# A change to a kernel

A Trainium2 kernel in raw Bass. Each change is traced through the code before it is run; then its result is given, and at the end why.

## The inputs

From the reference program:

~~~python
kernel_name = 'mk_decoder_preln_d2_seqx_r8_7bdd04'
~~~

The reference program's inputs, by name, type and shape:

~~~text
x: float32 [2, 512, 128]
ctx_1024: float32 [2, 154, 128]
L0_attn_w_qkv: float32 [3072, 128]
L0_attn_w_out: float32 [128, 1024]
L0_xattn_Wq: float32 [128, 128]
L0_xattn_bq: float32 [128]
L0_xattn_Wk: float32 [128, 128]
L0_xattn_bk: float32 [128]
L0_xattn_Wv: float32 [128, 128]
L0_xattn_bv: float32 [128]
L0_xattn_Wo: float32 [128, 128]
L0_xattn_bo: float32 [128]
L0_ffn_w_gate: float32 [352, 128]
L0_ffn_w_up: float32 [352, 128]
L0_ffn_w_down: float32 [128, 352]
L1_attn_Wq: float32 [6, 128, 128]
L1_attn_bq: float32 [6, 128]
L1_attn_Wk: float32 [6, 128, 128]
L1_attn_bk: float32 [6, 128]
L1_attn_Wv: float32 [6, 128, 128]
L1_attn_bv: float32 [6, 128]
L1_attn_Wo: float32 [6, 128, 128]
L1_attn_bo: float32 [6, 128]
L1_attn_omega: float32 [6, 8, 8]
L1_attn_g1: float32 [6, 128]
L1_attn_be1: float32 [6, 128]
L1_attn_W1: float32 [6, 128, 512]
L1_attn_bf1: float32 [6, 512]
L1_attn_W2: float32 [6, 512, 128]
L1_attn_bf2: float32 [6, 128]
L1_attn_g2: float32 [6, 128]
L1_attn_be2: float32 [6, 128]
L1_xattn_Wq: float32 [128, 128]
L1_xattn_bq: float32 [128]
L1_xattn_Wk: float32 [128, 128]
L1_xattn_bk: float32 [128]
L1_xattn_Wv: float32 [128, 128]
L1_xattn_bv: float32 [128]
L1_xattn_Wo: float32 [128, 128]
L1_xattn_bo: float32 [128]
L1_ffn_Wqkv: float32 [6, 128, 3072]
L1_ffn_q_scale: float32 [6, 64]
L1_ffn_k_scale: float32 [6, 64]
L1_ffn_Wo: float32 [6, 1024, 128]
L1_ffn_ln_g: float32 [6, 128]
L1_ffn_ln_b: float32 [6, 128]
L1_ffn_W1: float32 [6, 128, 682]
L1_ffn_b1: float32 [6, 682]
L1_ffn_W2: float32 [6, 341, 128]
L1_ffn_b2: float32 [6, 128]
~~~

## The kernel

This version passes the check below. Parts that the changes do not touch are left out, as marked.

~~~python
import math
from contextlib import ExitStack, contextmanager
import concourse.bass as bass
from concourse import mybir
F32 = mybir.dt.float32
BF16 = mybir.dt.bfloat16
ALU = mybir.AluOpType
ACT = mybir.ActivationFunctionType
AX = mybir.AxisListType.X
B, T, C = 2, 512, 128
N = B * T
NT = T // 128
S = 154
SH = S // 2
H, D = 16, 64
NP = H // 2
WIN = 32
INNER = H * D
# ... lines 19 to 21 left out
HS, DS = 16, 8
# ... lines 23 to 26 left out
NEG = -1e30
STAGE = 6
LAST = 'ABCDEF'[STAGE - 1]
class Signal:
    every = []
    def __init__(self, book, name, sem):
        self.book = book.setdefault(name, {"key": {}, "per": {}})
        self.sem, self.name, self.n = sem, name, 0
        self.loop = None
        Signal.every.append(self)
    def mark(self, key=None):
        self.n += 1
        if key is not None:
            self.book["key"][key] = (Loop.now, self.n)
        return self.sem, 1
    def value(self, loop, n):
        if loop is None:
            return n
        per = self.book["per"].get(loop, 0)
        if Loop.now == loop:
            return Loop.reg * per + n if per else n
        return n + (LAYERS - 1) * per
    def at(self, key):
        loop, n = self.book["key"].get(key, (None, 1))
        return self.sem, self.value(loop, n)
# ... lines 52 to 54 left out
def layers(eng, name, trips=LAYERS):
    before = {s: s.n for s in Signal.every}
    with eng.Fori(0, trips) as reg:
# ... lines 58 to 60 left out
        if s.n != n:
            s.book["per"][name] = s.n - n
            s.n = n + trips * (s.n - n)
# ... lines 64 to 69 stand in the diff
        def sg(name):
            return Signal(book, name, c.enter_context(nc.semaphore(name)))
        def raw(name):
            return c.enter_context(nc.semaphore(name))
        ps = c.enter_context(nc.psum_tensor("ps", [128, 8, 512], F32))
        x = sb("x", [128, N])
# ... lines 76 to 82 stand in the diff
        sq = sb("sq", [128, B, T])
        rs = sb("rs", [128, B, T])
        xn = sb("xn", [128, B, T])
        big = sb("big", [128, 38000])
# ... lines 87 to 100 left out
        full = [sg(f"full{k}") for k in range(8)]
        free = [sg(f"free{k}") for k in range(8)]
        taken = [Signal(book, f"taken{k}", None) for k in range(8)]
        dve_step, act_step, pool_step = sg("dve_step"), sg("act_step"), sg("pool_step")
        const_in, stored = raw("const_in"), raw("stored")
        centred, squared, rooted, normed = sg("centred"), sg("squared"), sg("rooted"), sg("normed")
        x_new = sg("x_new")
        S_ = {}
        def take(pe, *banks):
            for k in banks:
                t = taken[k]
                per = t.book["per"].get(Loop.now, 0) if Loop.now else 0
                v = (Loop.reg * per + t.n) if per else t.n
                if t.n > 0:
                    pe.wait_ge(free[k].sem, v)
                t.mark()
# ... lines 117 to 122 stand in the diff
            if center:
                take(pe, bank)
                pe.matmul(ps[:, bank, :], mean_m[:, :], src, start=True, stop=True).then_inc(*full[bank].mark((key, b, "mean")))
            pe.wait_ge(*squared.at((key, b)))
            take(pe, bank)
            pe.matmul(ps[:, bank, :], mean_m[:, :], sq[:, b, :], start=True, stop=True).then_inc(*full[bank].mark((key, b, "var")))
        def norm_dve(dve, key, b, bank, src, center=True, out_=None):
            if center:
                dve.wait_ge(*full[bank].at((key, b, "mean")))
                dve.tensor_tensor(xc[:, b, :], src, ps[:, bank, :], ALU.subtract).then_inc(*centred.mark((key, b)))
                dve.wait_ge(*centred.at((key, b)))
            dve.wait_ge(*rooted.at((key, b)))
            dve.tensor_tensor(xn[:, b, :] if out_ is None else out_, xc[:, b, :] if center else src, rs[:, b, :],
                              ALU.mult).then_inc(*normed.mark((key, b)))
        def norm_act(act, key, b, bank, src, eps, center=True, wait=()):
            if center:
                act.wait_ge(*centred.at((key, b)))
                act.sem_inc(free[bank].mark()[0], 1)
                act.activation(sq[:, b, :], xc[:, b, :], ACT.Square).then_inc(*squared.mark((key, b)))
            else:
                for w in wait:
                    act.wait_ge(*w)
                act.activation(sq[:, b, :], src, ACT.Square).then_inc(*squared.mark((key, b)))
            act.wait_ge(*full[bank].at((key, b, "var")))
            step(act, act_step, act.activation(rs[:, b, :], ps[:, bank, :], ACT.Ln, bias=eps5[:, eps:eps + 1]))
            act.sem_inc(free[bank].mark()[0], 1)
            act.activation(rs[:, b, :], rs[:, b, :], ACT.Exp, scale=-0.5).then_inc(*rooted.mark((key, b)))
        ar = Area()
        Wqkv = ar(5, INNER)
        Wo = ar(NP, C)
        QT = ar(NP, T)
        KT = ar(NP, T)
        V = ar(NT, INNER)
# ... lines 156 to 169 stand in the diff
        b1 = ar(6)
# ... lines 171 to 250 stand in the diff
                    last = pe.matmul(ps[:, 6, :], Wo[:, p, :], OT[:, p, :], start=p == 0, stop=p == NP - 1)
# ... lines 252 to 404 stand in the diff
            else:
                pe.wait_ge(*shifted.at(("F1", b)))
        cols = lambda b: slice(T * b, T * b + T)
        fix = sb("fix", [128, 3100])
        fat = [0]
        def keep(*dims):
# ... lines 411 to 413 left out
            assert fat[0] <= 3100, fat[0]
# ... lines 415 to 437 left out
        PE_ = a2(HS, S)
# ... lines 439 to 452 left out
        qb = a2(3, 88)
        eg = a2(2, I0)
        q_ready, k_ready, vv_ready = sg("q_ready"), sg("k_ready"), sg("vv_ready")
# ... lines 456 to 464 stand in the diff
            pe.matmul(ps[:, 0, :], w[:, 0, :], xn[:, b, :], start=True, stop=True).then_inc(*full[0].mark((key, b, "q")))
            take(pe, 1)
            pe.matmul(ps[:, 1, 0:S], w[:, 1, :], ctxT[:, b, :], start=True, stop=True).then_inc(*full[1].mark((key, b, "k")))
            take(pe, 2)
            for hf in range(2):
                last = pe.matmul(ps[0:SH, 2, 128 * hf:128 * hf + 128], ctxT[:, b, SH * hf:SH * hf + SH], w[:, 2, :],
                                 start=True, stop=True)
            last.then_inc(*full[2].mark((key, b, "v")))
        def qkv_act(act, key, b, bias):
            act.wait_ge(*full[0].at((key, b, "q")))
            act.activation(qt, ps[:, 0, :], ACT.Identity, bias=bias[:, 0:1]).then_inc(*q_ready.mark((key, b)))
            read(act, 0, q_ready, (key, b))
            act.wait_ge(*full[1].at((key, b, "k")))
            act.activation(kt, ps[:, 1, 0:S], ACT.Identity, bias=bias[:, 1:2]).then_inc(*k_ready.mark((key, b)))
            read(act, 1, k_ready, (key, b))
            act.wait_ge(*full[2].at((key, b, "v")))
            src = ps[0:SH, 2, 0:256].rearrange("p (a c) -> p a c", a=2)
            if key == "B":
                ins = act.activation(vt[0:SH, :, :], src, ACT.Copy)
            else:
                src = ps[0:SH, 2, 0:256].rearrange("p (a d) -> p a d", d=DS)
                ins = act.activation(vt1.rearrange("p a (h d) -> p (a h) d", d=9)[0:SH, :, 0:DS], src, ACT.Copy)
            ins.then_inc(*vv_ready.mark((key, b)))
            read(act, 2, vv_ready, (key, b))
        def out_pe(pe, key, b, w, src, wait):
            pe.wait_ge(*wait)
            take(pe, 3)
            pe.matmul(ps[:, 3, :], w, src, start=True, stop=True).then_inc(*full[3].mark((key, b, "y")))
        def out_dve(dve, key, b, bias, bank=3):
            dve.wait_ge(*full[bank].at((key, b, "y")))
            dve.scalar_tensor_tensor(x[:, cols(b)], ps[:, bank, :], bias, x[:, cols(b)], ALU.add, ALU.add)\
                .then_inc(*x_new.mark((key, b)))
            read(dve, bank, x_new, (key, b))
        def b_pe(pe):
            for b in range(B):
                norm_pe(pe, "B1", b, b, x[:, cols(b)], wait=(x_new.at(("A", b)),))
# ... lines 501 to 527 left out
        def b_act(act):
            for b in range(B):
                norm_act(act, "B1", b, b, None, 0)
            for b in range(B):
                qkv_act(act, "B", b, Bb)
                for t in range(NT + 1):
# ... lines 534 to 537 left out
                    if t > 0:
# ... lines 539 to 541 left out
                        act.activation(pt2[0:SH, u % 2, 0:256], ps[0:SH, k, 0:256], ACT.Copy).then_inc(*b_turn.mark((b, u)))
                        read(act, k, b_turn, (b, u))
                act.wait_ge(*full[2].at(("B", b, "o")))
                act.activation(ctxo, ps[:, 2, :], ACT.Identity, bias=Bb[:, 2:3]).then_inc(*b_ctx.mark(("B", b)))
                read(act, 2, b_ctx, ("B", b))
        def b_dve(dve):
            for b in range(B):
                norm_dve(dve, "B1", b, b, x[:, cols(b)])
            for b in range(B):
                for t in range(NT + 1):
                    if t < NT:
# ... lines 553 to 558 left out
                        for r in range(TOPK // 8):
                            src = sc_[:, i, :] if r == 0 else rem[:, i, :]
# ... lines 561 to 747 left out
        def e_act(act):
            for b in range(B):
                norm_act(act, "E1", b, b, None, 0)
            for b in range(B):
                qkv_act(act, "E", b, Eb)
                for t in range(NT):
                    for h in range(HS):
# ... lines 755 to 758 left out
                        ins = act.activation(PE_[:, h, :], ps[:, k, S * j:S * j + S], ACT.Exp, bias=mx[:, 1, h:h + 1], scale=DS ** -0.5)
# ... lines 760 to 833 left out
        def d_pe_layer(pe, L):
            pe.wait_ge(d_loaded, L * (16 * 7) + 16 * 7)
            pe.wait_ge(*d_om.at("om"))
            for b in range(B):
# ... lines 838 to 855 left out
                for ch in range(3):
                    take(pe, ch)
                    sl = slice(128 * ch, 128 * ch + 128)
# ... lines 859 to 869 left out
                for ch in range(NT):
                    sl = slice(128 * ch, 128 * ch + 128)
# ... lines 872 to 972 left out
        def d_dve_layer(dve, L):
# ... lines 974 to 977 left out
            for b in range(B):
                dve.wait_ge(*d_om.at("om"))
                dve.sem_inc(d_in.mark(b)[0], 1)
                for ch in range(3):
                    k = 3 + ch
                    dve.wait_ge(*full[k].at(("D", b, "st", ch)))
                    ins = dve.tensor_tensor(st[:, ch, :], ps[:, k, 0:144], own, ALU.mult)
                    if ch > 0:
                        step(dve, dve_step, ins)
                        ins = dve.tensor_tensor(st[:, ch, :], st[:, ch - 1, :], st[:, ch, :], ALU.add)
# ... lines 988 to 1029 left out
                dve.tensor_tensor(x[:, cols(b)], x[:, cols(b)], o[:, cols(b)], ALU.add).then_inc(*x_new.mark(("D", b)))
# ... lines 1031 to 1049 left out
        def f_pe_layer(pe, L):
# ... lines 1051 to 1055 left out
            for b in range(B):
                pe.wait_ge(*affine.at(("F", b)))
                for i, (c0, m) in enumerate(DIC):
                    for j in range(2):
                        k = 2 * i + j
                        take(pe, k)
                        pe.matmul(ps[0:m, k, :], W1[:, DI * j + c0:DI * j + c0 + m], xn[:, b, :], start=True, stop=True)\
                            .then_inc(*full[k].mark(("F", b, "f", k)))
# ... lines 1064 to 1067 left out
                last.then_inc(*full[6].mark(("F", b, "f2")))
        def f_pe(pe):
            for b in range(B):
                norm_pe(pe, "F0", b, b, x[:, cols(b)], wait=(x_new.at(("E", b)),))
# ... lines 1072 to 1074 left out
        def f_act_layer(act, L):
# ... lines 1076 to 1078 left out
            for b in range(B):
                act.wait_ge(*normed.at(("F1", b)))
                act.activation(xn[:, b, :], xn[:, b, :], ACT.Identity, bias=lng[:, 1:2], scale=lng[:, 0:1]).then_inc(*affine.mark(("F", b)))
            for b in range(B):
                for i, (c0, m) in enumerate(DIC):
                    k = 2 * i + 1
                    act.wait_ge(*full[k].at(("F", b, "f", k)))
                    if b == 1:
                        act.wait_ge(*f_mul.at((0, i)))
                    act.activation(fg[0:m, i, :], ps[0:m, k, :], ACT.Gelu, bias=b1[0:m, 3 + i:4 + i]).then_inc(*gg.mark((b, i)))
# ... lines 1089 to 1101 left out
        def f_dve_layer(dve, L):
            dve.wait_ge(fa_loaded, L * 48 + 48)
            for j in range(4):
                ins = dve.tensor_scalar(tab[:, j, :], tab0[:, j, :], scl[:, j:j + 1], None, ALU.mult)
# ... lines 1106 to 1109 left out
            for b in range(B):
                dve.wait_ge(*x_new.at(("F", b)))
# ... lines 1112 to 1116 left out
            for b in range(B):
                for i, (c0, m) in enumerate(DIC):
                    k = 2 * i
                    dve.wait_ge(*full[k].at(("F", b, "f", k)))
                    dve.wait_ge(*gg.at((b, i)))
                    if b == 1:
                        dve.wait_ge(*full[6].at(("F", 0, "f2")))
# ... lines 1124 to 1126 left out
                dve.wait_ge(*full[6].at(("F", b, "f2")))
                dve.scalar_tensor_tensor(x[:, cols(b)], ps[:, 6, :], lng[:, 2:3], x[:, cols(b)], ALU.add, ALU.add).then_inc(*x_new.mark(("Ff", b)))
                read(dve, 6, x_new, ("Ff", b))
            dve.sem_inc(f_used.mark("layer")[0], 1)
        def f_dve(dve):
            step(dve, dve_step, dve.memset(xsh[:, :, :], 0.0))
            step(dve, dve_step, dve.memset(P, 0.0))
            for b in range(B):
                norm_dve(dve, "F0", b, b, x[:, cols(b)])
                dve.tensor_copy(aside[:, b, :], x[:, cols(b)]).then_inc(*x_new.mark(("aside", b)))
                dve.wait_ge(*x_new.at(("aside", b)))
                dve.wait_ge(*normed.at(("F0", b)))
                dve.tensor_copy(x[:, cols(b)], xn[:, b, :]).then_inc(*x_new.mark(("F0", b)))
                dve.wait_ge(*x_new.at(("F0", b)))
            dve.wait_ge(f_const, 48)
            with layers(dve, "F") as L:
                f_dve_layer(dve, L)
            for b in range(B):
                dve.wait_ge(*x_new.at(("Ff", b)))
# ... lines 1146 to 1152 stand in the diff
        def ff_weights(sp, l):
            for dst, name in ((W1, "F_w1"), (W2.rearrange("p a b -> p (a b)"), "F_w2"), (b1, "F_b1"), (lng[:, 0:2], "F_ln"), (lng[:, 2:3], "F_b2")):
                sp.dma_start(dst, A[name][bass.ds(l * 128, 128), :]).then_inc(ff_loaded, 16)
        def f_sp(sp):
            sp.wait_ge(*x_new.at(("E", 1)))
            for dst, name in ((tab0, "tabF"), (seg, "seg"), (spread, "spread")):
                sp.dma_start(dst, A[name]).then_inc(f_const, 16)
            fa_weights(sp, 0)
            ff_weights(sp, 0)
            with layers(sp, "F", LAYERS - 1) as L:
                sp.wait_ge(*x_new.at(("F", 1)))
# ... lines 1164 to 1167 left out
        def load(eng, dst, src, sem):
            eng.dma_start(dst, src).then_inc(sem, 16)
        n_const = 18 * 16
        @block.sync
        def _(sp):
# ... lines 1173 to 1182 left out
            sp.wait_ge(*x_new.at((LAST if STAGE < 6 else "F_end", 1)))
# ... lines 1184 to 1186 left out
        def _(pe):
# ... lines 1188 to 1204 left out
        def _(act):
# ... lines 1206 to 1224 left out
        def _(dve):
# ... lines 1226 to 1231 left out
            attn_dve(dve, "A", False)
# ... lines 1233 to 1238 left out
            if STAGE >= 5:
                e_dve(dve)
            if STAGE >= 6:
# ... lines 1242 to 1248 stand in the diff
def swapped(w):
    w = w.reshape(*w.shape[:-1], H, 2, D // 2)
    return w[..., ::-1, :].reshape(*w.shape[:-3], INNER)
# ... lines 1252 to 1255 left out
def more(a, f, np):
# ... lines 1257 to 1263 left out
    for j, n in enumerate(("gate", "up")):
        for ch in range(3):
            part = f("L0_ffn_w_" + n)[128 * ch:128 * ch + 128]
# ... lines 1267 to 1289 left out
    a["F_wo"] = rows(g("Wo").reshape(L, NP, 128, C).transpose(0, 2, 1, 3).reshape(L, 128, NP * C))
    sw = lambda v: np.concatenate([v[:, D // 2:], v[:, :D // 2]], 1)
# ... lines 1292 to 1294 left out
    def parts(v):
        z = np.zeros((L, 3 * 128, v.shape[2]), np.float32)
        z[:, :DI] = v
        return z.reshape(L, 3, 128, -1).transpose(0, 2, 1, 3)
    a["F_w2"] = rows(parts(g("W2")).reshape(L, 128, 3 * C))
# ... lines 1300 to 1311 stand in the diff
    import concourse.bacc as bacc
    from concourse.bass_utils import run_bass_kernel_spmd as run
    f = lambda name: np.asarray(inp[name])
    a = {}
    a["x"] = f("x").reshape(N, C).T
    a["mean_m"] = np.full((128, 128), 1 / 128, np.float32)
    a["ident"] = np.eye(128, dtype=np.float32)
# ... lines 1319 to 1325 stand in the diff
    a["eps5"] = e
    half = np.arange(0, D, 2, dtype=np.float32)
    freqs = np.arange(T, dtype=np.float32)[:, None] * (1.0 / 10000.0 ** (half / D)).astype(np.float32)[None, :]
    cos, sin = np.cos(freqs).T, np.sin(freqs).T
    cos2 = np.concatenate([cos] * 4, 0)
    sin2 = np.concatenate([-sin, sin] * 2, 0)
    a["tab0"] = np.stack([cos2, sin2, cos2, sin2], 1).astype(np.float32)
    base = (half + 0.4 * D) / (1.4 * D)
    power = (np.arange(T, dtype=np.float32) - T // 2) / (WIN // 2)
    sc = (base[:, None] ** power[None, :]).astype(np.float32)
    sc = np.concatenate([sc] * 4, 0)
# ... lines 1337 to 1342 left out
    for turn in range(2):
        nc = bacc.Bacc("TRN2", target_bir_lowering=False, num_devices=1)
        A = {k: nc.dram_tensor(f"in_{k}", v.shape, mybir.dt.from_np(v.dtype), kind="ExternalInput").ap() for k, v in a.items()}
# ... lines 1346 to 1349 left out
~~~

## The check

Each version is built for the chip and then run in the instruction-level simulator with its race detector on. The run must end, and the outputs must be finite and agree with the reference within bounds. A version can fail by a data race, a semaphore race, a deadlock, NaN or inf, wrong values, a read of memory that it has not written, or a refusal by the build. The simulator fills memory that was never written with NaN and refuses most reads of bytes that still belong to an earlier tile. The race detector takes semaphore waits and drains, with what follows from them, as order. Queue order serves between TensorE's matmuls and transposes, except in the row-tile case below; on another engine it does not order a compute instruction's write after an earlier compute instruction's read, whatever the distance. It also counts as data races, when nothing orders them, two engines on one PSUM bank and 32-partition quadrant, reads included; two matmuls from different row tiles of one tiling mode into one bank and quadrant; and two Pool instructions in which different Q7 cores both read or both write the same 16 partitions, the cores being counted from each operand's start partition. A wait on an engine's compute instruction covers its earlier compute instructions. Most reads of SBUF or PSUM bytes last written under another tensor's name are refused, padding included.

## Change 1, to the kernel above

~~~diff
--- before.py
+++ after.py
@@ -64,6 +64,7 @@
     Loop.now = None
 def build(nc, A, out, book, stage=99):
     Signal.every = []
+    nc.disable_value_cache = True
     with ExitStack() as c:
         def sb(name, shape, dt=F32):
             return c.enter_context(nc.sbuf_tensor(name, shape, dt))
@@ -76,7 +77,7 @@
         mean_m = sb("mean_m", [128, 128])
         ident = sb("ident", [128, 128])
         identb = sb("identb", [128, 128], BF16)
-        band = sb("band", [128, 160], BF16)
+        band = sb("band", [128, 480], BF16)
         ones = sb("ones", [1, 128])
         eps5 = sb("eps5", [128, 4])
         xc = sb("xc", [128, B, T])
@@ -117,6 +118,9 @@
         def step(eng, sgn, ins, extra=None):
             ins.then_inc(*sgn.mark(("step", sgn.n)))
             eng.wait_ge(*sgn.at(("step", sgn.n - 1)))
+        def read(eng, bank, sgn, key):
+            eng.wait_ge(*sgn.at(key))
+            eng.sem_inc(free[bank].mark()[0], 1)
         def norm_pe(pe, key, b, bank, src, wait=(), center=True):
             for w in wait:
                 pe.wait_ge(*w)
@@ -156,14 +160,15 @@
         OT = ar(NP, T)
         tab0 = ar(4, T)
         tab = ar(4, T)
-        P = ar(2, 2, 256)
-        PT = ar(2, 2, 256)
+        P = ar(3, 4, 256)
+        PT = ar(2, 4, 128)
+        PTb = ar(2, 4, 32)
+        knr = ar(2, T)
         tmp = ar(4, T)
         sqh = ar(4, T)
-        rk = ar(T)
         rq = ar(NT, H)
-        seg = ar(NP, H)
-        spread = ar(NP, 128)
+        seg = ar(2)
+        spread = ar(128)
         scl = ar(4)
         W1 = ar(2 * DI)
         W2 = ar(3, C)
@@ -171,80 +176,88 @@
         fg = QT[:, 0:3, :]
         fh = QT[:, 3:6, :]
         lng = ar(3)
-        nm = sb("nm", [128, 2, 8])
+        nm = sb("nm", [128, 3, 16])
         QKV = ("q", "r", "k", "s")
         wsel = {"q": 0, "k": 1, "v": 2, "r": 3, "s": 4}
         roped, raised, v_ready, k_sq, q_sq = sg("roped"), sg("raised"), sg("v_ready"), sg("k_sq"), sg("q_sq")
         part1, part2 = sg("part1"), sg("part2")
         k_norm, q_norm, k_raised = sg("k_norm"), sg("q_norm"), sg("k_raised")
+        guarded, turned_b = sg("guarded"), sg("turned_b")
         topped, exped, scaled, turned, merged = sg("topped"), sg("exped"), sg("scaled"), sg("turned"), sg("merged")
         tabs_ready, gated, shifted = sg("tabs_ready"), sg("gated"), sg("shifted")
         attn_loaded, ffn_loaded = raw("attn_loaded"), raw("ffn_loaded")
+        UNITS = 2 * NP
+        def unit(u):
+            return u // 2, 2 * (u % 2), 2 * (u % 2)
         def attn_pe(pe, key, src, l2):
             for b in range(B):
                 src_ready(pe, key, b)
-                for p in range(NP):
-                    for j, w in enumerate(QKV):
-                        take(pe, j)
-                        pe.matmul(ps[:, j, :], Wqkv[:, wsel[w], 128 * p:128 * p + 128], src(b), start=True, stop=True)\
-                            .then_inc(*full[j].mark((key, b, p)))
+                for p in range(NP + 1):
+                    if p < NP:
+                        for j, w in enumerate(QKV):
+                            take(pe, j)
+                            pe.matmul(ps[:, j, :], Wqkv[:, wsel[w], 128 * p:128 * p + 128], src(b), start=True, stop=True)\
+                                .then_inc(*full[j].mark((key, b, p)))
+                        t, hf = p // 2, p % 2
+                        take(pe, 4)
+                        pe.matmul(ps[:, 4, :], src(b)[:, 128 * t:128 * t + 128], Wqkv[:, 2, 512 * hf:512 * hf + 512],
+                                  start=True, stop=True).then_inc(*full[4].mark((key, b, "v", p)))
                     if l2 and p > 0:
                         l2_pe(pe, key, b, p - 1)
-                if l2:
-                    l2_pe(pe, key, b, NP - 1)
-                for t in range(NT):
-                    for hf in range(2):
-                        take(pe, 4 + hf)
-                        pe.matmul(ps[:, 4 + hf, :], src(b)[:, 128 * t:128 * t + 128], Wqkv[:, 2, 512 * hf:512 * hf + 512],
-                                  start=True, stop=True).then_inc(*full[4 + hf].mark((key, b, "v", t)))
-                if l2:
-                    pe.wait_ge(*k_norm.at((key, b)))
-                    for p in range(NP):
-                        k = p % 4
-                        take(pe, k)
-                        pe.matmul(ps[:, k, :], spread[0:16, p, :], rk[0:16, :], start=True, stop=True)\
-                            .then_inc(*full[k].mark((key, b, "kn", p)))
-                units = [(p, t) for p in range(NP) for t in range(NT)]
-                for u in range(len(units) + 2):
-                    if u < len(units):
-                        p, t = units[u]
-                        sl = 2 * (u % 2)
-                        k0 = WIN if t == 0 else 0
-                        pe.wait_ge(*(k_raised if l2 else roped).at((key, b, p) if l2 else (key, b, p, "k")))
+                for u in range(UNITS + 3):
+                    if u < UNITS:
+                        p, t0, sl = unit(u)
                         pe.wait_ge(*roped.at((key, b, p, "q")))
+                        pe.wait_ge(*(k_raised.at((key, b, p)) if l2 else roped.at((key, b, p, "k"))))
                         take(pe, sl, sl + 1)
                         for h in range(2):
-                            pe.matmul(ps[:, sl + h, k0:160], identb[:, :], band[:, k0:160], start=True, stop=False)
-                            last = pe.matmul(ps[:, sl + h, k0:160], QT[64 * h:64 * h + 64, p, 128 * t:128 * t + 128],
-                                             KT[64 * h:64 * h + 64, p, 128 * t - WIN + k0:128 * t + 128],
-                                             start=False, stop=True)
-                            last.then_inc(*full[sl + h].mark((key, b, p, t)))
-                    if 1 <= u <= len(units):
-                        p, t = units[u - 1]
-                        pb, tb = (u - 1) % 2, 4 + (u - 1) % 2
-                        pe.wait_ge(*scaled.at((key, b, p, t)))
-                        take(pe, tb)
-                        for h in range(2):
+                            m0 = 0 if t0 == 0 else 160
+                            pe.matmul(ps[:, sl + h, 0:320], identb[:, :], band[:, m0:m0 + 320], start=True, stop=False)
+                        for i in range(2):
+                            t = t0 + i
+                            k0 = WIN if t == 0 else 0
+                            for h in range(2):
+                                last = pe.matmul(ps[:, sl + h, 160 * i + k0:160 * i + 160],
+                                                 QT[64 * h:64 * h + 64, p, 128 * t:128 * t + 128],
+                                                 KT[64 * h:64 * h + 64, p, 128 * t - WIN + k0:128 * t + 128],
+                                                 start=False, stop=i == 1)
+                                if i == 1:
+                                    last.then_inc(*full[sl + h].mark((key, b, u)))
+                    if 0 <= u - 2 < UNITS:
+                        w = u - 2
+                        p, t0, _ = unit(w)
+                        tb = 4 + w % 2
+                        pe.wait_ge(*scaled.at((key, b, w)))
+                        take(pe, tb, 6)
+                        for j in range(4):
+                            last = pe.transpose(ps[:, tb, 128 * j:128 * j + 128], P[:, w % 3, j, 96 + WIN:256], ident[:, :])
+                        last.then_inc(*full[tb].mark((key, b, w)))
+                        for j in range(4):
+                            if t0 + j % 2 > 0:
+                                last = pe.transpose(ps[:, 6, 32 * j:32 * j + 32], P[0:32, w % 3, j, 0:128], ident[0:32, 0:32])
+                        last.then_inc(*full[6].mark((key, b, w)))
+                    if u >= 3:
+                        w = u - 3
+                        p, t0, _ = unit(w)
+                        pe.wait_ge(*turned.at((key, b, w)))
+                        if w == 0:
+                            pe.wait_ge(*v_ready.at((key, b, NP - 1)))
+                        if t0 == 0:
+                            take(pe, 7)
+                        for j in range(4):
+                            h, t = j // 2, t0 + j % 2
+                            f = 128 * p + 64 * h
+                            last = pe.matmul(ps[64 * h:64 * h + 64, 7, 128 * t:128 * t + 128], V[:, t, f:f + 64],
+                                             PT[:, w % 2, j, :], start=True, stop=t == 0)
+                        pe.wait_ge(*turned_b.at((key, b, w)))
+                        for j in range(4):
+                            h, t = j // 2, t0 + j % 2
+                            f = 128 * p + 64 * h
                             if t > 0:
-                                pe.transpose(ps[:, tb, 256 * h:256 * h + 128], P[:, pb, h, 0:128], ident[:, :])
-                            last = pe.transpose(ps[:, tb, 256 * h + 128:256 * h + 256], P[:, pb, h, 128:256], ident[:, :])
-                        last.then_inc(*full[tb].mark((key, b, p, t)))
-                    if u >= 2:
-                        p, t = units[u - 2]
-                        pb, ob = u % 2, 6 + p % 2
-                        pe.wait_ge(*turned.at((key, b, p, t)))
-                        if t == 0:
-                            take(pe, ob)
-                            if p == 0:
-                                pe.wait_ge(*v_ready.at((key, b, NT - 1)))
-                        for h in range(2):
-                            o = ps[64 * h:64 * h + 64, ob, 128 * t:128 * t + 128]
-                            f = 128 * p + 64 * h
-                            last = pe.matmul(o, V[:, t, f:f + 64], PT[:, pb, h, 128:256], start=True, stop=t == 0)
-                            if t > 0:
-                                last = pe.matmul(o, V[96:128, t - 1, f:f + 64], PT[96:128, pb, h, 0:128],
-                                                 start=False, stop=True, tile_position=(96, 64 * h))
-                        last.then_inc(*full[ob].mark((key, b, p, t)))
+                                last = pe.matmul(ps[64 * h:64 * h + 64, 7, 128 * t:128 * t + 32], V[96:128, t - 1, f:f + 64],
+                                                 PTb[96:128, w % 2, j, :], start=False, stop=True, tile_position=(96, 64 * h),
+                                                 skip_group_check=True)
+                        last.then_inc(*full[7].mark((key, b, w)))
                 take(pe, 6)
                 for p in range(NP):
                     pe.wait_ge(*merged.at((key, b, p)))
@@ -252,153 +265,148 @@
                 last.then_inc(*full[6].mark((key, b, "y")))
         def l2_pe(pe, key, b, p):
             pe.wait_ge(*k_sq.at((key, b, p)))
+            take(pe, 5)
+            pe.matmul(ps[:, 5, :], spread[:, :], sqh[:, 2 + p % 2, :], start=True, stop=True).then_inc(*full[5].mark((key, b, "ssk", p)))
+            pe.wait_ge(*q_sq.at((key, b, p)))
             if p == 0:
-                take(pe, 6, 7)
-            m = pe.matmul(ps[0:16, 6, :], seg[:, p, :], sqh[:, 2 + p % 2, :], start=p == 0, stop=p == NP - 1)
-            pe.wait_ge(*q_sq.at((key, b, p)))
+                take(pe, 7)
             for t in range(NT):
                 last = pe.matmul(ps[:, 7, 16 * t + 2 * p:16 * t + 2 * p + 2], sqh[:, p % 2, 128 * t:128 * t + 128],
-                                 seg[:, 0, 0:2], start=True, stop=True)
+                                 seg[:, 0:2], start=True, stop=True)
             last.then_inc(*full[7].mark((key, b, "ssq", p)))
-            if p == NP - 1:
-                pass
         def attn_act(act, key, l2):
             for b in range(B):
-                for p in range(NP):
-                    if l2:
-                        if p >= 2:
-                            act.wait_ge(*full[7].at((key, b, "ssq", p - 2)))
-                        act.wait_ge(*full[0].at((key, b, p)))
-                        act.activation(sqh[:, p % 2, :], ps[:, 0, :], ACT.Square).then_inc(*q_sq.mark((key, b, p)))
-                        act.wait_ge(*full[2].at((key, b, p)))
-                        act.activation(sqh[:, 2 + p % 2, :], ps[:, 2, :], ACT.Square).then_inc(*k_sq.mark((key, b, p)))
-                for t in range(NT):
-                    for hf in range(2):
-                        act.wait_ge(*full[4 + hf].at((key, b, "v", t)))
-                        act.activation(V[:, t, 512 * hf:512 * hf + 512], ps[:, 4 + hf, :], ACT.Copy)\
-                            .then_inc(*(free[4].mark() if hf == 0 else v_ready.mark((key, b, t))))
-                    act.wait_ge(*v_ready.at((key, b, t)))
-                    act.sem_inc(free[5].mark()[0], 1)
+                for p in range(NP + 1):
+                    if p < NP:
+                        if l2:
+                            if p >= 2:
+                                act.wait_ge(*full[7].at((key, b, "ssq", p - 2)))
+                            act.wait_ge(*full[0].at((key, b, p)))
+                            act.activation(sqh[:, p % 2, :], ps[:, 0, :], ACT.Square).then_inc(*q_sq.mark((key, b, p)))
+                            act.wait_ge(*full[2].at((key, b, p)))
+                            act.activation(sqh[:, 2 + p % 2, :], ps[:, 2, :], ACT.Square).then_inc(*k_sq.mark((key, b, p)))
+                        t, hf = p // 2, p % 2
+                        act.wait_ge(*full[4].at((key, b, "v", p)))
+                        act.activation(V[:, t, 512 * hf:512 * hf + 512], ps[:, 4, :], ACT.Copy).then_inc(*v_ready.mark((key, b, p)))
+                        read(act, 4, v_ready, (key, b, p))
+                    if l2 and p > 0:
+                        w = p - 1
+                        kn = knr[:, w % 2, :]
+                        act.wait_ge(*guarded.at((key, b, w)))
+                        step(act, act_step, act.activation(kn, kn, ACT.Ln, scale=2.0 ** 20))
+                        act.activation(kn, kn, ACT.Exp, scale=-0.5, bias=eps5[:, 3:4]).then_inc(*k_norm.mark((key, b, w)))
                 if l2:
-                    act.wait_ge(*part1.at((key, b, "guard")))
-                    step(act, act_step, act.activation(rk[0:16, :], rk[0:16, :], ACT.Ln, scale=2.0 ** 20))
-                    act.activation(rk[0:16, :], rk[0:16, :], ACT.Exp, scale=-0.5, bias=eps5[0:16, 3:4])\
-                        .then_inc(*k_norm.mark((key, b)))
+                    act.wait_ge(*guarded.at((key, b, "q")))
                     step(act, act_step, act.activation(rq, rq, ACT.Ln, scale=2.0 ** 20))
                     act.activation(rq, rq, ACT.Exp, scale=-0.5, bias=eps5[:, 3:4]).then_inc(*q_norm.mark((key, b)))
-                units = [(p, t) for p in range(NP) for t in range(NT)]
-                for u in range(len(units) + 1):
-                    if u < len(units):
-                        p, t = units[u]
-                        sl, pb = 2 * (u % 2), u % 2
-                        k0 = WIN if t == 0 else 0
-                        act.wait_ge(*topped.at((key, b, p, t)))
-                        for h in range(2):
-                            sc = rq8[:, t, 2 * p + h:2 * p + h + 1] if l2 else D ** -0.5
-                            ins = act.activation(P[:, pb, h, 96 + k0:256], ps[:, sl + h, k0:160], ACT.Exp,
-                                                 bias=nm[:, u % 2, 2 + h:3 + h], scale=sc,
-                                                 accum_out=nm[:, u % 2, 4 + h:5 + h])
-                            if h == 0:
+                for u in range(UNITS + 2):
+                    if u < UNITS:
+                        p, t0, sl = unit(u)
+                        act.wait_ge(*topped.at((key, b, u)))
+                        for j in range(4):
+                            h, i = j // 2, j % 2
+                            sc = rq8[:, t0 + i, 2 * p + h:2 * p + h + 1] if l2 else D ** -0.5
+                            ins = act.activation(P[:, u % 3, j, 96:256], ps[:, sl + h, 160 * i:160 * i + 160], ACT.Exp,
+                                                 bias=nm[:, u % 3, 4 + j:5 + j], scale=sc, accum_out=nm[:, u % 3, 8 + j:9 + j])
+                            if j == 1:
                                 ins.then_inc(*free[sl].mark())
-                            else:
-                                ins.then_inc(*exped.mark((key, b, p, t)))
-                        act.wait_ge(*exped.at((key, b, p, t)))
-                        act.sem_inc(free[sl + 1].mark()[0], 1)
-                    if u >= 1:
-                        p, t = units[u - 1]
-                        tb, pb = 4 + (u - 1) % 2, (u - 1) % 2
-                        act.wait_ge(*full[tb].at((key, b, p, t)))
-                        src_ = ps[:, tb, :].rearrange("p (h k) -> p h k", h=2)
-                        if t == 0:
-                            ins = act.activation(PT[:, pb, :, 128:256], src_[:, :, 128:256], ACT.Copy)
-                        else:
-                            step(act, act_step, act.activation(PT[96:128, pb, :, 0:128], src_[96:128, :, 0:128], ACT.Copy))
-                            ins = act.activation(PT[:, pb, :, 128:256], src_[:, :, 128:256], ACT.Copy)
-                        ins.then_inc(*turned.mark((key, b, p, t)))
-                        act.wait_ge(*turned.at((key, b, p, t)))
-                        act.sem_inc(free[tb].mark()[0], 1)
+                        ins.then_inc(*exped.mark((key, b, u)))
+                        read(act, sl + 1, exped, (key, b, u))
+                    if u >= 2:
+                        w = u - 2
+                        tb = 4 + w % 2
+                        act.wait_ge(*full[tb].at((key, b, w)))
+                        act.activation(PT[:, w % 2, :, :], ps[:, tb, :].rearrange("p (j k) -> p j k", j=4), ACT.Copy)\
+                            .then_inc(*turned.mark((key, b, w)))
+                        read(act, tb, turned, (key, b, w))
         rq8 = sb("rq8", [128, NT, H])
         def attn_dve(dve, key, l2):
             for b in range(B):
-                for p in range(NP):
-                    for j, w in enumerate(QKV):
-                        if l2 and w == "q":
-                            dve.wait_ge(*q_sq.at((key, b, p)))
-                        elif l2 and w == "k":
-                            dve.wait_ge(*k_sq.at((key, b, p)))
-                        else:
-                            dve.wait_ge(*full[j].at((key, b, p)))
-                        if (b, p) != (0, 0):
-                            pp = (b, p - 1) if p else (b - 1, NP - 1)
-                            dve.wait_ge(*roped.at((key, *pp, "q" if j < 2 else "k")))
-                        dve.tensor_tensor(tmp[:, j, :], ps[:, j, :], (tab if l2 else tab0)[:, j, :], ALU.mult)\
-                            .then_inc(*(part1 if j < 2 else part2).mark((key, b, p, j)))
-                        dve.wait_ge(*(part1 if j < 2 else part2).at((key, b, p, j)))
-                        dve.sem_inc(free[j].mark()[0], 1)
+                for p in range(NP + 1):
+                    if p < NP:
+                        for j, w in enumerate(QKV):
+                            if l2 and w == "q":
+                                dve.wait_ge(*q_sq.at((key, b, p)))
+                            elif l2 and w == "k":
+                                dve.wait_ge(*k_sq.at((key, b, p)))
+                            else:
+                                dve.wait_ge(*full[j].at((key, b, p)))
+                            if (b, p) != (0, 0):
+                                pp = (b, p - 1) if p else (b - 1, NP - 1)
+                                dve.wait_ge(*roped.at((key, *pp, "q" if j < 2 else "k")))
+                            part = part1 if j < 2 else part2
+                            dve.tensor_tensor(tmp[:, j, :], ps[:, j, :], (tab if l2 else tab0)[:, j, :], ALU.mult)\
+                                .then_inc(*part.mark((key, b, p, j)))
+                            read(dve, j, part, (key, b, p, j))
+                    if l2 and p > 0:
+                        w = p - 1
+                        dve.wait_ge(*full[5].at((key, b, "ssk", w)))
+                        if w >= 2:
+                            dve.wait_ge(*k_raised.at((key, b, w - 2)))
+                        elif b > 0:
+                            dve.wait_ge(*k_raised.at((key, b - 1, NP - 2 + w)))
+                        dve.tensor_scalar(knr[:, w % 2, :], ps[:, 5, :], 1e-24, None, ALU.max).then_inc(*guarded.mark((key, b, w)))
+                        read(dve, 5, guarded, (key, b, w))
                 if l2:
                     dve.wait_ge(*full[7].at((key, b, "ssq", NP - 1)))
-                    step(dve, dve_step, dve.tensor_scalar(rk[0:16, :], ps[0:16, 6, :], 1e-24, None, ALU.max))
-                    dve.sem_inc(free[6].mark()[0], 1)
                     dve.tensor_scalar(rq, ps[:, 7, 0:64].rearrange("p (t h) -> p t h", t=NT), 1e-24, None, ALU.max)\
-                        .then_inc(*part1.mark((key, b, "guard")))
-                    dve.wait_ge(*part1.at((key, b, "guard")))
-                    dve.sem_inc(free[7].mark()[0], 1)
-                    for p in range(NP):
-                        k = p % 4
-                        dve.wait_ge(*full[k].at((key, b, "kn", p)))
-                        dve.wait_ge(*roped.at((key, b, p, "k")))
-                        dve.tensor_tensor(KT[:, p, :], KT[:, p, :], ps[:, k, :], ALU.mult)\
-                            .then_inc(*k_raised.mark((key, b, p)))
-                        dve.wait_ge(*k_raised.at((key, b, p)))
-                        dve.sem_inc(free[k].mark()[0], 1)
+                        .then_inc(*guarded.mark((key, b, "q")))
+                    read(dve, 7, guarded, (key, b, "q"))
                     dve.wait_ge(*q_norm.at((key, b)))
                     step(dve, dve_step, dve.tensor_scalar(rq8[:, :, :], rq, 8.0, None, ALU.mult))
-                units = [(p, t) for p in range(NP) for t in range(NT)]
-                for u in range(len(units) + 1):
-                    if u < len(units):
-                        p, t = units[u]
-                        sl, i = 2 * (u % 2), u % 2
-                        k0 = WIN if t == 0 else 0
-                        dve.wait_ge(*full[sl].at((key, b, p, t)))
-                        dve.wait_ge(*full[sl + 1].at((key, b, p, t)))
-                        if u >= 2:
-                            dve.wait_ge(*exped.at((key, b, *units[u - 2])))
-                        step(dve, dve_step, dve.tensor_reduce(nm[:, i, 0:2], ps[:, sl:sl + 2, k0:160], AX, ALU.max))
+                for u in range(UNITS + 4):
+                    if u < UNITS:
+                        p, t0, sl = unit(u)
+                        i = u % 3
+                        dve.wait_ge(*full[sl].at((key, b, u)))
+                        dve.wait_ge(*full[sl + 1].at((key, b, u)))
+                        step(dve, dve_step, dve.tensor_reduce(nm[:, i, 0:4], ps[:, sl:sl + 2, 0:320].rearrange("p h (i k) -> p h i k", i=2),
+                                                              AX, ALU.max))
                         if l2:
-                            step(dve, dve_step, dve.tensor_tensor(nm[:, i, 0:2], nm[:, i, 0:2], rq8[:, t, 2 * p:2 * p + 2], ALU.mult))
-                        dve.tensor_scalar(nm[:, i, 2:4], nm[:, i, 0:2], -1.0 if l2 else -D ** -0.5, None, ALU.mult)\
-                            .then_inc(*topped.mark((key, b, p, t)))
-                    if u >= 1:
-                        p, t = units[u - 1]
-                        i = (u - 1) % 2
-                        k0 = WIN if t == 0 else 0
-                        dve.wait_ge(*exped.at((key, b, p, t)))
-                        step(dve, dve_step, dve.reciprocal(nm[:, i, 6:8], nm[:, i, 4:6]))
-                        for h in range(2):
-                            ins = dve.tensor_scalar(P[:, i, h, 96 + k0:256], P[:, i, h, 96 + k0:256],
-                                                    nm[:, i, 6 + h:7 + h], None, ALU.mult)
-                        ins.then_inc(*scaled.mark((key, b, p, t)))
-                        if t == 1 and p > 0:
-                            merge_dve(dve, key, b, p - 1)
-                merge_dve(dve, key, b, NP - 1)
+                            step(dve, dve_step, dve.tensor_tensor(
+                                nm[:, i, 0:4].rearrange("p (h i) -> p h i", h=2), nm[:, i, 0:4].rearrange("p (h i) -> p h i", h=2),
+                                rq8[:, t0:t0 + 2, 2 * p:2 * p + 2].rearrange("p i h -> p h i"), ALU.mult))
+                        dve.tensor_scalar(nm[:, i, 4:8], nm[:, i, 0:4], -1.0 if l2 else -D ** -0.5, None, ALU.mult)\
+                            .then_inc(*topped.mark((key, b, u)))
+                    if 1 <= u <= UNITS:
+                        w = u - 1
+                        i = w % 3
+                        dve.wait_ge(*exped.at((key, b, w)))
+                        step(dve, dve_step, dve.reciprocal(nm[:, i, 12:16], nm[:, i, 8:12]))
+                        dve.tensor_tensor(P[:, i, :, 96:256], P[:, i, :, 96:256],
+                                          nm[:, i, 12:16].unsqueeze(2).to_broadcast([128, 4, 160]), ALU.mult)\
+                            .then_inc(*scaled.mark((key, b, w)))
+                    if 2 <= u < UNITS + 2:
+                        w = u - 2
+                        j0 = 1 if w % 2 == 0 else 0
+                        v = lambda a: a.rearrange("p (h i k) -> p h i k", h=2, i=2)[96:128, :, j0:2, :]
+                        dve.wait_ge(*full[6].at((key, b, w)))
+                        dve.tensor_copy(v(PTb[:, w % 2, :, :].rearrange("p j k -> p (j k)")), v(ps[:, 6, 0:128]))\
+                            .then_inc(*turned_b.mark((key, b, w)))
+                        read(dve, 6, turned_b, (key, b, w))
+                    if u >= 4 and (u - 4) % 2 == 1:
+                        merge_dve(dve, key, b, (u - 4) // 2)
                 dve.wait_ge(*full[6].at((key, b, "y")))
                 dve.tensor_tensor(x[:, T * b:T * b + T], x[:, T * b:T * b + T], ps[:, 6, :], ALU.add)\
                     .then_inc(*x_new.mark((key, b)))
-                dve.wait_ge(*x_new.at((key, b)))
-                dve.sem_inc(free[6].mark()[0], 1)
+                read(dve, 6, x_new, (key, b))
         def merge_dve(dve, key, b, p):
-            ob = 6 + p % 2
-            dve.wait_ge(*full[ob].at((key, b, p, NT - 1)))
-            dve.tensor_copy(OT[:, p, :], ps[:, ob, :]).then_inc(*merged.mark((key, b, p)))
-            dve.wait_ge(*merged.at((key, b, p)))
-            dve.sem_inc(free[ob].mark()[0], 1)
-        def attn_pool(pool, key):
-            for b in range(B):
-                for p in range(NP):
-                    pool.wait_ge(*part1.at((key, b, p, 1)))
-                    pool.tensor_tensor(QT[:, p, :], tmp[:, 0, :], tmp[:, 1, :], ALU.add).then_inc(*roped.mark((key, b, p, "q")))
-                    pool.wait_ge(*part2.at((key, b, p, 3)))
-                    pool.tensor_tensor(KT[:, p, :], tmp[:, 2, :], tmp[:, 3, :], ALU.add).then_inc(*roped.mark((key, b, p, "k")))
+            dve.wait_ge(*full[7].at((key, b, 2 * p + 1)))
+            dve.tensor_copy(OT[:, p, :], ps[:, 7, :]).then_inc(*merged.mark((key, b, p)))
+            read(dve, 7, merged, (key, b, p))
+        def attn_pool(pool, key, l2):
+            for b in range(B):
+                for p in range(NP + 1):
+                    if p < NP:
+                        pool.wait_ge(*part1.at((key, b, p, 1)))
+                        pool.tensor_tensor(QT[:, p, :], tmp[:, 0, :], tmp[:, 1, :], ALU.add).then_inc(*roped.mark((key, b, p, "q")))
+                        pool.wait_ge(*part2.at((key, b, p, 3)))
+                        pool.tensor_tensor(KT[:, p, :], tmp[:, 2, :], tmp[:, 3, :], ALU.add).then_inc(*roped.mark((key, b, p, "k")))
+                    if l2 and p > 0:
+                        w = p - 1
+                        pool.wait_ge(*roped.at((key, b, w, "k")))
+                        pool.wait_ge(*k_norm.at((key, b, w)))
+                        pool.tensor_tensor(KT[:, w, :], KT[:, w, :], knr[:, w % 2, :], ALU.mult).then_inc(*k_raised.mark((key, b, w)))
         def src_ready(pe, key, b):
             if key == "A":
                 pe.wait_ge(*normed.at(("A2", b)))
@@ -456,9 +464,6 @@
         picked, b_exp, b_prob, b_turn, b_ctx = sg("picked"), sg("b_exp"), sg("b_prob"), sg("b_turn"), sg("b_ctx")
         signed, q4, turned4, expg, hgate = sg("signed"), sg("q4"), sg("turned4"), sg("expg"), sg("hgate")
         kb_ready, e_max, e_exp, e_turn_a, e_turn_d, e_norm = sg("kb_ready"), sg("e_max"), sg("e_exp"), sg("e_turn_a"), sg("e_turn_d"), sg("e_norm")
-        def read(eng, bank, sgn, key):
-            eng.wait_ge(*sgn.at(key))
-            eng.sem_inc(free[bank].mark()[0], 1)
         def qkv_pe(pe, key, b, w):
             pe.wait_ge(*normed.at((key + "1", b)))
             take(pe, 0)
@@ -1146,7 +1151,7 @@
                 dve.tensor_tensor(x[:, cols(b)], x[:, cols(b)], aside[:, b, :], ALU.add).then_inc(*x_new.mark(("F_end", b)))
         def f_pool(pool):
             with layers(pool, "F") as L:
-                attn_pool(pool, "F")
+                attn_pool(pool, "F", True)
         def fa_weights(sp, l):
             for dst, name in ((Wqkv.rearrange("p a b -> p (a b)"), "F_w"), (scl, "F_scl"), (Wo.rearrange("p a b -> p (a b)"), "F_wo")):
                 sp.dma_start(dst, A[name][bass.ds(l * 128, 128), :]).then_inc(fa_loaded, 16)
@@ -1242,7 +1247,7 @@
                 f_dve(dve)
         @block.gpsimd
         def _(pool):
-            attn_pool(pool, "A")
+            attn_pool(pool, "A", False)
             if STAGE >= 6:
                 f_pool(pool)
         print([(taken[k].n, free[k].n) for k in range(8)])
@@ -1300,12 +1305,8 @@
     a["F_b1"] = rows(np.concatenate([parts(g("b1")[:, :DI, None])[..., 0], parts(g("b1")[:, DI:, None])[..., 0]], 2))
     a["F_ln"] = rows(np.stack([g("ln_g"), g("ln_b")], 2))
     a["F_b2"] = rows(g("b2")[:, :, None])
-    seg = np.zeros((128, NP, H), np.float32)
-    spread = np.zeros((128, NP, 128), np.float32)
-    for p in range(NP):
-        for j in range(2):
-            seg[64 * j:64 * j + 64, p, 2 * p + j] = 1
-            spread[2 * p + j, p, 64 * j:64 * j + 64] = 1
+    seg = (i[:, None] // D == np.arange(2)[None, :]).astype(np.float32)
+    spread = (i[:, None] // D == i[None, :] // D).astype(np.float32)
     a["seg"], a["spread"] = seg, spread
 def kernel(**inp):
     import numpy as np
@@ -1319,7 +1320,9 @@
     import ml_dtypes
     a["identb"] = np.eye(128).astype(ml_dtypes.bfloat16)
     q, k = np.arange(128)[:, None], np.arange(160)[None, :]
-    a["band"] = np.where((k >= q) & (k <= q + WIN), 0.0, NEG).astype(ml_dtypes.bfloat16)
+    see = (k >= q) & (k <= q + WIN)
+    see = np.concatenate([see & (k >= WIN), see, see], 1)
+    a["band"] = np.where(see, 0.0, NEG).astype(ml_dtypes.bfloat16)
     a["ones"] = np.ones((1, 128), np.float32)
     e = np.zeros((128, 4), np.float32)
     e[:] = [1e-5, 1e-6, math.log(0.25), 10 * math.log(2)]
~~~

### Trace

1. The hunks, in order.
- `nc.disable_value_cache = True` on the builder object.
- `band` grows from 160 to 480 bf16 columns.
- `read` moves up. It waits a signal, then increments `free[bank]`.
- Area: `P` (3,4,256), `PT` (2,4,128), new `PTb` and `knr`; `rk` goes, `seg` and `spread` shrink.
- `nm` becomes [128,3,16]. New signals are `guarded` and `turned_b`.
- `attn_pe` uses 16 units of two heads by two query tiles: scores in banks 0-3, transposes in 4/5 and 6, output in 7. V projection uses bank 4, and key norms use bank 5.
- `attn_act`, `attn_dve`, `merge_dve` and `attn_pool` follow. Pool now does the key scaling.
- Host arrays `seg`, `spread` and `band` change.

2. Does the Area hold? In fp32 words: Wqkv 5120, Wo 1024, and QT, KT, V, OT at 4096 each give 22528. tab0 and tab add 4096, making 26624. P 3072, PT 1024, PTb 256 and knr 1024 make 32000. tmp and sqh make 36096, and rq, seg, spread and scl make 36294. `W1` depends on `DI`, whose line is left out, so the total is not closed here. The printed pieces stay below 38000.

3. Bank counts per batch, with l2. Bank 4 takes 8 V plus 8 units, freed by ACT's `read(act, 4, ...)` and `read(act, tb, ...)`. Bank 5 takes 8 `ssk` plus 8 units, freed by DVE 8 times and ACT 8. Bank 6 takes 16 units plus `y`, freed by DVE 17 times. Bank 7 takes 1 `ssq` plus 8 pairs, freed once by guard `"q"` and 8 times by merges. Banks 0-3 are freed 8 times by DVE and 8 by ACT. All balance.

4. Does the norm pipeline stall? PE at p=2 issues QKV 2, V 2, then `l2_pe` for 1. That takes bank 5, freed by `guarded` 0. DVE does this at its p=1, after QKV 1 and full `ssk` 0, which PE issued at p=1. ACT at p=2 needs `ssq` 0, also from PE's p=1. At p=8, only the norm of 7 remains. `knr` slot w%2 is rewritten after `k_raised` w-2; for b=1 and w=0 the key is (0,6). No cycle.

5. Does the unit pipeline stall? At PE u=0, scores 0 go to banks 0 and 1. At u=2, scores 2 retake banks 0 and 1 after the exp of 0, then transposes of 0 wait `scaled` 0, made by DVE at its u=1. At u=3, transposes of 1 take bank 6, freed by DVE's copy of 0 at its u=2. Output of unit 2 at u=5 takes bank 7. DVE's u=5 merges pair 0 after waiting full[6] for unit 3, which PE issued earlier in its u=5. The last merge is at u=19, (19-4)//2=7. This closes.

6. Slot reuse. `P[u%3]` for unit 3 is overwritten by exp after `topped` 3. DVE at u=2 waited full[6] of unit 0, so both transpose sets of unit 0 are over. `PT[w%2]`: for w=2, ACT waits transposes of 2, issued after output matmuls of 0, and the Trainium skill's TensorE page has matmuls complete in program order. `PTb` is covered likewise by full[6]. `nm[:, i, 12:16]` is rewritten three units later, after scaled -> transpose -> full[6]. No race here.

7. Initial bytes. Transposes read `P[0:32, w%3, j, 0:128]`, of which columns 0:96 are not written by exp. In F, `dve.memset(P, 0.0)` covers all three slots. For A the lines before `attn_dve` are left out. `PTb[96:128]` is written by the DVE copy for t>0 and read for t>0 only, so tile 0 is never missed.

8. Score masks. At t0=0, `band[:, 0:320]` gives NEG in columns 0:32, which the key matmul skips with k0=32. The band has start=True across 0:320, so both tiles' key matmuls accumulate onto set bits. The two heads have different banks, hence their row tiles 0 and 64 never meet in one bank. Exp reads only written columns.

9. The 32-row transpose: the mask needs k >= q, so keys 0..31 matter only for queries 0..31. Columns 96:128 of P become partitions 96:128. The tail matmul therefore adds into the first 32 columns of tile t. The geometry is right.

10. Does the tail really add? The lines are `V[:, t, f:f + 64], PT[:, w % 2, j, :], start=True, stop=t == 0` for all four j, and only then, after `turned_b`, `start=False, stop=True, tile_position=(96, 64 * h)` on `128 * t:128 * t + 32`. All go to bank 7. Unit 0 (t0=0): j=0 writes columns 0:128, partitions 0-63; j=1 starts on 128:256. The tail is for t=1 alone, whose bits are the latest set, so it adds.

11. Unit 1 (t0=2): j=0 starts on columns 256:384, partitions 0-63, setting bits. j=1 starts on 384:512, same partitions, same bank. The Trainium skill's PSUM page says a `first_mm` matmul clears bits over the whole 2 KiB bank on the quadrants written, leaving the data. So the bits of columns 256:384 are now clear. j=2 and j=3 repeat this on partitions 64-127.

12. The tail for t=2, start=False, onto columns 256:288 then finds clear bits and overwrites, on both heads. Queries 0..31 of tile 2 lose the sum over their in-tile keys and keep only the previous-tile part. The tail for t=3 finds its bits set and adds properly. The removed code issued each tile's tail immediately after its own start, so no later start intervened.

13. Is this repaired later? `merge_dve` copies bank 7 directly to `OT`, and `Wo` projects it into `x`. Nothing recomputes it. It happens in every odd unit, all eight pairs, both batches, in A and each F layer. The values stay finite: the overwritten columns hold probability-weighted V.

14. Could a check stop it first? The tail carries `skip_group_check=True`. The start on tile 3 while tile 2 has stop=False carries none. What that check tracks is not shown, so a refusal is possible but not established.

15. Remaining places. DVE takes one PSUM input at most in each new op, and Pool touches only SBUF (`QT`, `KT`, `knr`, `tmp`). Pool's KT rewrite waits `roped` first. `spread` is block-diagonal, so bank 5 holds the per-head key norm on all 64 rows, which matches `knr`.

16. Ranking: the cleared bits in bank 7 for tile 2 are certain on every schedule, so the likely result is finite wrong values. A refusal over matmul groups is the lesser possibility. The forecast is wrong values.

Verdict before the run: it gives wrong values (chance of passing: 5 in 100).

### Result

The version deadlocked.

~~~text
DeadlockException: Deadlock detected!
simulate(): machine quiescent with 54 timeline(s) still parked — deadlock:
  core 0 I-10600: parked on SemWait { wait: SyncWait { sync_type: semaphore, id: 100, ant_name: Some("full0"), wait_mode: sem_ge_imm, wait_value: Some(12), wait_reg: None }, receive_overhead_ns: 7 }
  core 0 I-16634: parked on SemWait { wait: SyncWait { sync_type: semaphore, id: 131, ant_name: Some("part1"), wait_mode: sem_ge_imm, wait_value: Some(2), wait_reg: None }, receive_overhead_ns: 35 }
[cut]
~~~

## Trying a fix

I-10600 waits for full0 at 12; I-16634 waits for part1 at 2. The latter matches Pool's first wait in A; the former matches DVE's first QKV wait. The rest is cut. `full[j].mark((key, b, p))` and the new `full[sl + h].mark((key, b, u))` use the same tuple, and the book keeps the later count. Unit 0 follows eight projections in bank 0, so its mark is 12 if three norm marks precede, likely, and projection 0 is 4. DVE asks for 12, writes no `tmp`, Pool stalls, and scores need `roped`. The score line set this off; a separate tag on it and its two waits cures every bank 0-3 collision. Steps 10 to 12 hold as well: each tail must follow its own start.

~~~diff
--- before.py
+++ after.py
@@ -223,5 +223,5 @@
                                                  start=False, stop=i == 1)
                                 if i == 1:
-                                    last.then_inc(*full[sl + h].mark((key, b, u)))
+                                    last.then_inc(*full[sl + h].mark((key, b, "sc", u)))
                     if 0 <= u - 2 < UNITS:
                         w = u - 2
@@ -241,4 +241,5 @@
                         p, t0, _ = unit(w)
                         pe.wait_ge(*turned.at((key, b, w)))
+                        pe.wait_ge(*turned_b.at((key, b, w)))
                         if w == 0:
                             pe.wait_ge(*v_ready.at((key, b, NP - 1)))
@@ -249,9 +250,5 @@
                             f = 128 * p + 64 * h
                             last = pe.matmul(ps[64 * h:64 * h + 64, 7, 128 * t:128 * t + 128], V[:, t, f:f + 64],
-                                             PT[:, w % 2, j, :], start=True, stop=t == 0)
-                        pe.wait_ge(*turned_b.at((key, b, w)))
-                        for j in range(4):
-                            h, t = j // 2, t0 + j % 2
-                            f = 128 * p + 64 * h
+                                             PT[:, w % 2, j, :], start=True, stop=True)
                             if t > 0:
                                 last = pe.matmul(ps[64 * h:64 * h + 64, 7, 128 * t:128 * t + 32], V[96:128, t - 1, f:f + 64],
@@ -359,6 +356,6 @@
                         p, t0, sl = unit(u)
                         i = u % 3
-                        dve.wait_ge(*full[sl].at((key, b, u)))
-                        dve.wait_ge(*full[sl + 1].at((key, b, u)))
+                        dve.wait_ge(*full[sl].at((key, b, "sc", u)))
+                        dve.wait_ge(*full[sl + 1].at((key, b, "sc", u)))
                         step(dve, dve_step, dve.tensor_reduce(nm[:, i, 0:4], ps[:, sl:sl + 2, 0:320].rearrange("p h (i k) -> p h i k", i=2),
                                                               AX, ALU.max))
~~~

Projection and score marks no longer share a key, so DVE's first wait falls to the projection's own count. Each tail now follows its own start, finds its bits set and adds. The earlier `turned_b` wait closes no cycle: DVE makes it at u = w + 2, before PE's u = w + 3. No count or space changes. Risks are the matmul group check, with the start now closed before a tail that skips it, and left-out initialisation of `P` in A. Chance of passing: 77 in 100.

The patched version passed the check.

The run confirms that the deadlock is gone and the values agree; the patched version was not run on a chip. It cures both faults. The tail order and `stop=True` were never run alone, so no run shows that either is needed. For the order the ground is the clearing of the bits, as in steps 10 to 12; that clearing gives no reason for `stop=True`. The `turned_b` wait now precedes all four full-size output matmuls; it could stand before the first tail instead. The base of three norm marks was a guess at left-out lines.

## Why change 1 failed

On one signal, a key must stand for the count that its waits mean. The rule comes from the code: `self.book["key"][key] = (Loop.now, self.n)` overwrites on a repeat. Before the change the scores used `(key, b, p, t)`, which no projection shares. A chip would hang too, because the emitted waits form the cycle.

The second fault rests on the Trainium skill's PSUM page: a start clears the bits of its whole bank and quadrants. The removed code put each tail next to its own start.

The trace in hindsight. Step 4's "No cycle" is false: it took each `.at(key)` to mean the matmul its name suggests. Step 3's "All balance" is true, but a count of takes and frees does not show which mark a wait asks for. No step resolved a key to a number.

Writing down the two counts that bank 0 records under `("A", 0, 0)` would have revealed it. Step 5's pipeline also assumed that the projections finish.

Steps 10 to 13 name a second fault that by the Trainium skill's PSUM page would harm a chip. The failing version never reached it, since the deadlock comes first, and the patched version no longer has it, so no run shows it by itself. Step 16 was wrong to rank it first.

To carry over. When a change renames the keys of a signal that looks its wait values up by key, list every key marked on each semaphore and resolve the first waits to numbers, since a repeated key silently moves the earlier wait.
